# A change to a kernel

A Trainium2 kernel in raw Bass. Each change is traced through the code before it is run; then its result is given, and at the end why.

## The inputs

From the reference program:

~~~python
kernel_name = 'mk_adj_preln_d4_adj_r2_356be4'
~~~

The reference program's inputs, by name, type and shape:

~~~text
x: float32 [2048, 512]
adj: float32 [2048, 2048]
L0_gnn_W_seq: float32 [512, 512]
L0_gnn_a1: float32 [32]
L0_gnn_a2: float32 [32]
L0_gnn_W_out: float32 [512, 512]
L0_gnn_b_out: float32 [512]
L1_gnn_W: float32 [8, 512, 64]
L1_gnn_a1: float32 [8, 64]
L1_gnn_a2: float32 [8, 64]
L1_gnn_W1: float32 [256, 512]
L1_gnn_b1: float32 [256]
L1_gnn_W2: float32 [128, 256]
L1_gnn_b2: float32 [128]
L1_gnn_W3: float32 [256, 128]
L1_gnn_b3: float32 [256]
L1_gnn_W4: float32 [512, 256]
L1_gnn_b4: float32 [512]
L2_gnn_adj_scaling_factor: float32 []
L2_gnn_weight: float32 [512, 512]
L2_gnn_wgt_alpha: float32 []
L2_gnn_act_alpha: float32 []
L2_gnn_act_alpha2: float32 []
~~~

## The kernel

This version passes the check below. Parts that the changes do not touch are left out, as marked.

~~~python
from contextlib import ExitStack, contextmanager
import numpy as np
import concourse.bass as bass
from concourse import mybir
ALU = mybir.AluOpType
ACT = mybir.ActivationFunctionType
AXX = mybir.AxisListType.X
dt = mybir.dt
F32, F16, BF16, U8, I8, I32, FP8 = dt.float32, dt.float16, dt.bfloat16, dt.uint8, dt.int8, dt.int32, dt.float8e4
ds = bass.ds
P = 128
N, D = 2048, 512
NT = N // P
KT = D // P
CH = 4
NC = NT // CH
# ... lines 17 to 22 left out
EPS = 1e-5
# ... lines 24 to 32 left out
        self.sem, self.depth = sem, depth
# ... lines 34 to 39 left out
class Chain:
    def __init__(self, eng, sem, start=0):
        self.eng, self.sem, self.count = eng, sem, start
    def __call__(self, ins):
        ins.then_inc(self.sem, 1)
        self.count = self.count + 1
        self.eng.wait_ge(self.sem, self.count)
# ... lines 47 to 56 left out
    def sem(name):
        SEMS.append(nc.alloc_semaphore(name))
        return SEMS[-1]
    return sb, pb, sem
def prepare(nc, k):
    H = k.heads[0]
    with ExitStack() as ctx:
        sb, pb, sem = scope(nc, ctx)
# ... lines 65 to 82 left out
        stats, stats_in, ln, sd_made = (sem(f"s_{n}") for n in ("stats", "stats_in", "ln", "sd"))
# ... lines 84 to 127 left out
        def _(dve):
            def statistics(t):
                dve.wait_ge(x_in[t // CH], 16)
                dve.bn_stats(k.bn6[:, t, :], k.X[:, t, :]).then_inc(stats, 1)
# ... lines 132 to 148 left out
            def norm(c):
                chunk_norm(dve, k, c, stats, stats_in, Chain(dve, ln, CHUNK_LN * c), sd_made)
# ... lines 151 to 153 left out
            norm(0)
# ... lines 155 to 163 left out
            for t in range(NT):
# ... lines 165 to 174 left out
                if c + 1 < NC and s == 1:
                    norm(c + 1)
# ... lines 177 to 180 left out
            dve.tensor_scalar(k.ecol[:, NT:2 * NT], k.ecol[:, 0:NT], -1.0, 1.0, ALU.mult, ALU.add)
        @block.scalar
        def _(act):
            def root(c):
                cs = slice(CH * c, CH * c + CH)
                act.wait_ge(ln, CHUNK_LN * c + 1)
                act.activation(k.sd[:, cs], k.rv[:, cs], ACT.Sqrt).then_inc(sd_made, 1)
                act.wait_ge(ln, CHUNK_LN * (c + 1))
            def normed(t):
                if t % CH == 0:
                    root(t // CH)
                if t >= 2:
                    act.wait_ge(h_turned, t - 1)
                act.activation(h[t % 2][:], k.X[:, t, :], ACT.Relu, bias=k.nmr[:, t:t + 1], scale=k.rstd[:, t:t + 1]).then_inc(h_made, 1)
            def straight(t):
                act.wait_ge(adj_in[t % CH], 16 * (t // CH) + 16)
                if t >= 2:
                    act.wait_ge(a8_out[t % 2], 16 * (t // 2))
                act.activation(a8[t % 2][:], stage[t % CH][:], ACT.Copy, scale=EDGE, accum_out=k.rowcnt[:, t:t + 1]).then_inc(a8_made, 1)
            def values(t):
                act.wait_ge(v_done, t + 1)
                act.activation(k.V[:, t, :], psV[t % 2][:], ACT.Copy).then_inc(v_taken, 1)
            for t in range(2):
                normed(t)
            for t in range(NT):
                if t + 2 < NT:
                    normed(t + 2)
                straight(t)
                values(t)
        @block.tensor
        def _(pe):
            def exists(t):
                return not isinstance(t, int) or t < NT
            def before(t, lag):
                return not isinstance(t, int) or t >= lag
            def turn(t, s):
                pe.wait_ge(h_made, t + 1)
                if before(t, 1):
                    pe.wait_ge(hT_made, t)
                for f in range(KT):
                    last = pe.transpose(psT[:, f, :], h[s % 2][:, f * P:(f + 1) * P], k.ident[:])
                last.then_inc(h_turned, 1)
            def chunk(c):
                for s in range(CH):
                    t = CH * c + s
                    b = s % 2
                    if exists(t + 1):
                        turn(t + 1, s + 1)
                    pe.wait_ge(hT_made, t + 1)
                    if before(t, 2):
                        pe.wait_ge(v_taken, t - 1)
                    for f in range(KT):
                        last = pe.matmul(psV[b][:], hT[b][:, f, :], w[:, f, :], start=(f == 0), stop=(f == KT - 1))
                    last.then_inc(v_done, 1)
                    pe.wait_ge(ab_made, t + 1)
                    if before(t, 2):
                        pe.wait_ge(a_taken, t - 1)
                    for j in range(NT):
                        last = pe.transpose(ps_a[:, b, j, :], ab[b][:, j * P:(j + 1) * P], k.identb[:])
                    last.then_inc(a_turned, 1)
                    if isinstance(t, int) and t == 0:
                        pe.wait_ge(folded, 3)
                    if before(t, 1):
                        pe.wait_ge(r_taken, t)
                    for f in range(KT):
                        last = pe.matmul(psR[0:64, :], k.wab[:, 0, f, :], hT[b][:, f, :], start=(f == 0), stop=(f == KT - 1))
                    last.then_inc(r_done, 1)
            pe.wait_ge(consts, 3)
            pe.wait_ge(wl_in, 48)
            turn(0, 0)
            chunk(0)
            with pe.Fori(1, NC - 1) as c:
                chunk(c)
            chunk(NC - 1)
CHUNK_LN = 7
def chunk_norm(dve, k, c, stats, stats_in, did, sd_made, scale=None):
    cs = slice(CH * c, CH * c + CH)
    rs, nm = k.rstd[:, cs], k.nmr[:, cs]
    dve.wait_ge(stats, CH * c + CH)
    for t in range(CH * c, CH * c + CH):
        last = dve.bn_aggr(k.mv[:, t, :], k.bn6[:, t, :])
    last.then_inc(stats_in, 1)
    dve.wait_ge(stats_in, c + 1)
    did(dve.tensor_scalar(k.rv[:, cs], k.mv[:, cs, 1], EPS, None, ALU.add))
    dve.wait_ge(sd_made, c + 1)
    did(dve.reciprocal(rs, k.sd[:, cs]))
    newton(dve, did, rs, k.rv[:, cs], k.sd[:, cs])
    if scale is not None:
        did(dve.tensor_tensor(rs, rs, scale, ALU.mult))
    did(dve.scalar_tensor_tensor(nm, k.mv[:, cs, 0], -1.0, rs, ALU.mult, ALU.mult))
def fold(dve, k, i, j, prod):
    H = k.heads[i]
# ... lines 273 to 294 stand in the diff
        sb, pb, sem = scope(nc, ctx)
        w = k.w1
        h = [sb(f"ph{i}_{s}", [P, D], F32) for s in range(2)]
        hT = [sb(f"phT{i}_{s}", [P, KT, CW], F32) for s in range(2)]
        hs = sb(f"phs{i}", [P, NC, KT], F32)
        hb = sb(f"phb{i}", [P, KT, P], F32)
        psT = [pb(f"ppsT{i}_{s}", [P, KT, P]) for s in range(2)]
        psV = [pb(f"ppsV{i}_{s}", [P, D]) for s in range(2)]
        psR = [pb(f"ppsR{i}_{s}", [P, CW]) for s in range(2)]
        h_ready, v_ready, r_ready, m_ready = (sem(f"p{n}{i}") for n in ("h_ready", "v_ready", "r_ready", "m_ready"))
        s_ms = sem(f"p_ms{i}")
        t_done = sem(f"p_turned{i}")
        hT_taken, v_taken, r_taken = Ring(sem(f"p_hT{i}"), 2), Ring(sem(f"p_v{i}"), 2), Ring(sem(f"p_r{i}"), 2)
        S8 = [sb(f"S8_{s}", [P, N], U8) for s in range(CH)]
        I4 = sb("I4", [P, P], FP8)
        junk = sb("junk", [P, N], BF16)
        dsum = sb("dsum", [P, 1], F32)
        s8_in, s8_out = ([sem(f"{n}{s}") for s in range(CH)] for n in ("s8_in", "s8_out"))
        s8_sum, s8_diag, s8_deg, i4 = sem("s8_sum"), sem("s8_diag"), sem("s8_deg"), sem("i4")
        deg_moved = sem("deg_moved")
        AT = [sb(f"AT_{s}", [P, N], U8) for s in range(CH)]
        act_passed = sem(f"p_act_passed{i}")
        block = ctx.enter_context(nc.Block())
        @block.sync
        def _(sp):
            def both(c, s):
                sp.dma_start(S8[s][:], k.a8_dram[ds(CW * c + P * s, P), :]).then_inc(s8_in[s], 16)
                sp.dma_start(AT[s][:], k.at8_dram[:, ds(CH * c + s, 1), :].rearrange("p t n -> p (t n)")).then_inc(s8_in[s], 16)
            for s in range(CH):
                both(0, s)
            with sp.Fori(0, NC - 1) as c:
                for s in range(CH):
                    sp.wait_ge(s8_diag, 4 * c + (s + 1))
                    sp.dma_start(k.s8_dram[ds(CW * c + P * s, P), :], S8[s][:]).then_inc(s8_out[s], 16)
                for s in range(CH):
                    sp.wait_ge(s8_out[s], 16 * c + 16)
                    sp.wait_ge(s8_deg, 4 * c + (s + 1))
                    both(c + 1, s)
            for s in range(CH):
                sp.wait_ge(s8_diag, NT - CH + s + 1)
                sp.dma_start(k.s8_dram[N - CW + P * s:N - CW + P * (s + 1), :], S8[s][:]).then_inc(s8_out[s], 16)
            for s in range(CH):
                sp.wait_ge(s8_out[s], 16 * NC)
        @block.scalar
        def _(act):
            v_taken.fill(act)
            def norm_to(t, b):
                if not (isinstance(t, int) and t < 2):
                    act.wait_ge(t_done, t - 1)
                    passed(act, act_passed)
                act.activation(h[b][:], k.X[:, ds(t, 1), :].rearrange("p t n -> p (t n)"), ACT.Relu,
                               bias=k.nmr[:, ds(t, 1)], scale=k.rstd[:, ds(t, 1)]).then_inc(h_ready, 1)
            def values(t, b):
                act.wait_ge(v_ready, t + 1)
                act.activation(k.V[:, ds(t, 1), :].rearrange("p t n -> p (t n)"), psV[b][:], ACT.Copy).then_inc(v_taken.sem, 1)
            def degrees(t, s):
                act.wait_ge(s8_diag, t + 1)
                if not (isinstance(t, int) and t == 0):
                    act.wait_ge(deg_moved, t)
                passed(act, act_passed)
                act.activation(junk[:], S8[s][:].bitcast(FP8), ACT.Copy, accum_out=dsum[:]).then_inc(s8_deg, 1)
                act.wait_ge(s8_deg, t + 1)
                passed(act, act_passed)
                act.activation(k.deg[:, ds(t, 1)], dsum[:], ACT.Copy).then_inc(deg_moved, 1)
            def chunk(c):
                for s in range(CH):
                    t = CH * c + s
                    if not (isinstance(c, int) and c == NC - 1 and s >= 2):
                        norm_to(t + 2, s % 2)
                    if not (isinstance(c, int) and c == 0 and s == 0):
                        degrees(t - 1, (s - 1) % CH)
                    values(t, s % 2)
            for t in range(2):
                norm_to(t, t)
            for c in range(NC):
                chunk(c)
            degrees(NT - 1, CH - 1)
        @block.vector
        def _(dve):
            hT_taken.fill(dve)
# ... lines 375 to 377 left out
            def symmetric(c, s):
# ... lines 379 to 382 left out
                dve.tensor_tensor(a, a, AT[s][:].bitcast(FP8), ALU.add, saturate=False).then_inc(s8_sum, 1)
                dve.wait_ge(s8_sum, t + 1)
                dve.tensor_tensor(b, b, I4[:], ALU.add, saturate=False).then_inc(s8_diag, 1)
            def chunk(c, b):
# ... lines 387 to 397 left out
                dve.tensor_reduce(hs[:, ds(c, 1), :].rearrange("p c k -> p (c k)"), hT[b][:], AXX, ALU.add).then_inc(s_ms, 1)
# ... lines 399 to 404 left out
            dve.tensor_tensor(hs[:, 0:2, :], hs[:, 0:2, :], hs[:, 2:4, :], ALU.add).then_inc(s_ms, 1)
            dve.wait_ge(s_ms, NC + 1)
            dve.tensor_tensor(hs[:, 0, :], hs[:, 0, :], hs[:, 1, :], ALU.add).then_inc(s_ms, 1)
# ... lines 408 to 444 left out
def factors(nc, k, i):
    H = k.heads[i]
    POOL_TILES = 5
    with ExitStack() as ctx:
        sb, pb, sem = scope(nc, ctx)
# ... lines 450 to 467 left out
        def _(dve):
# ... lines 469 to 481 left out
            did = Chain(dve, s_step)
            did(dve.tensor_tensor(tb[:], psB[:], mxb[:].to_broadcast([P, NT, H]), ALU.subtract))
            did(dve.tensor_tensor(t0[:], psA[:], mxb[:].to_broadcast([P, NT, H]), ALU.add))
# ... lines 485 to 499 left out
        def _(pool):
            if i == 0:
# ... lines 502 to 504 left out
                pool.tensor_tensor(AT[:, NT - n:NT], AT[:, NT - n:NT], E.to_broadcast([P, n, N // 4]), ALU.add)
# ... lines 506 to 529 left out
def attend(nc, k, i):
# ... lines 531 to 540 left out
    with ExitStack() as ctx:
        sb, pb, sem = scope(nc, ctx)
# ... lines 543 to 554 left out
        act_cmp, dve_cmp, cut, pos_dve, pos_pool = (sem(f"{n}{i}") for n in ("act_cmp", "dve_cmp", "cut", "pos_dve", "pos_pool"))
# ... lines 556 to 621 left out
        def _(dve):
# ... lines 623 to 629 left out
            def step(n, j, h, head):
# ... lines 631 to 633 left out
                def cutting(g):
                    sl = slice(g * GT, (g + 1) * GT)
# ... lines 636 to 638 left out
                def complement(g):
                    if g not in k.comp_dve[i]:
                        return
                    sl = slice(g * GT, (g + 1) * GT)
# ... lines 643 to 666 left out
                if running(n, 2) and not k.merge_on_pool[i]:
                    out_ps.over(dve, G * (n - 2) + G - 1)
                    r = raw[u][:].rearrange("p t s l w -> p (t s) l w")
                    dve.scalar_tensor_tensor(r[:, :, 0, :], r[:, :, 1, :], 1.0 / LO, r[:, :, 0, :], ALU.mult,
                                             ALU.add).then_inc(merged, 1)
            def invert(n):
# ... lines 673 to 675 left out
                dve.reciprocal(inv[:], tot[:, :, DH:W]).then_inc(inverted, 1)
# ... lines 677 to 679 left out
        def _(pool):
# ... lines 681 to 691 left out
            def step(n, j, h, head):
                u = j % U
                v = 1 - u
                if running(n, 3):
                    prev = head - 1 - v
                    r = raw[v]
                    if k.merge_on_pool[i]:
# ... lines 699 to 703 left out
                        pool.tensor_tensor(q[:, :, 0, :], q[:, :, 0, :], q[:, :, 1, :], ALU.add).then_inc(merged, 1)
# ... lines 705 to 710 left out
                    pool.tensor_tensor(tot[:], r[:, :, 0, 0, :], r[:, :, 1, 0, :], ALU.add).then_inc(summed, 1)
                if u == 1 and running(n) and h:
                    rest(head + 1, 1 - j // 2)
                for g in k.on_pool[i]:
                    if running(n):
                        sl = slice(g * GT, (g + 1) * GT)
                        q = cg.index(g) * GT
                        pool.wait_ge(cut, G * n + g + 1)
                        pool.tensor_tensor(pos[u][:].bitcast(I32)[:, q:q + GT],
                                           k.AT8[:].bitcast(I32)[:, sl, u * HW // 4:(u + 1) * HW // 4],
                                           neg[u][:].bitcast(I32)[:, sl], ALU.add).then_inc(pos_pool, 1)
# ... lines 722 to 773 left out
def finish0(nc, k):
    with ExitStack() as ctx:
        sb, pb, sem = scope(nc, ctx)
# ... lines 777 to 786 left out
        o_copied, t_done, p_done, z_made, m_made, x_made, st_made = (
# ... lines 788 to 791 left out
        w1_in, multiplied, stats_in, ln, sd_made = (sem(f"o_{n}") for n in ("w1_in", "multiplied", "stats_in", "ln", "sd"))
# ... lines 793 to 864 left out
        def _(act):
# ... lines 866 to 871 left out
            def chunk(c, first):
                for s in range(CH):
                    t = 4 * c + s
                    act.wait_ge(t_done, t + 1)
                    if not (first and s < 2):
                        act.wait_ge(p_done, t - 1)
                    act.activation(oT[s % 2][:], psT[s % 2][:], ACT.Copy).then_inc(oT_taken.sem, 1)
                    if t >= 2:
                        expo(t - 2)
                    if c and s == 2:
                        root(c - 1)
                    if (c, s) == (1, 3):
                        act.wait_ge(wsteps, 2)
                        act.activation(sq[:], wflat, ACT.Square, accum_out=st[:, 2:3]).then_inc(wsq, 1)
                    if (c, s) == (2, 2):
                        act.wait_ge(wsteps, 3)
                        act.activation(st[:, 4:5], st[:, 3:4], ACT.Sqrt).then_inc(wroot, 1)
            def root(c):
                cs = slice(CH * c, CH * c + CH)
                act.wait_ge(ln, CHUNK_LN * c + 1)
                act.activation(k.sd[:, cs], k.rv[:, cs], ACT.Sqrt).then_inc(sd_made, 1)
            for c in range(NC):
                chunk(c, c == 0)
            for t in range(NT - 2, NT):
                expo(t)
            root(NC - 1)
        @block.vector
        def _(dve):
            dve.wait_ge(w_in, 32)
            def exponent(t):
                b = t % 2
                dve.wait_ge(p_done, t + 1)
                if t >= 2:
                    dve.wait_ge(x_made, t - 1)
                dve.tensor_tensor(z[b][:], psO[b][:], bias[:], ALU.add).then_inc(z_made, 1)
                dve.wait_ge(z_made, t + 1)
                dve.tensor_scalar(e[b][:], z[b][:], 0.0, None, ALU.min).then_inc(m_made, 1)
            def tile(t):
                b = t % 2
                e_taken.over(dve, t)
                dve.scalar_tensor_tensor(z[b][:], z[b][:], 0.0, e[b][:], ALU.max, ALU.add).then_inc(r_made, 1)
                dve.wait_ge(r_made, t + 1)
                dve.wait_ge(x_in[t // CH], 16)
                dve.scalar_tensor_tensor(k.X[:, t, :], z[b][:], -1.0, k.X[:, t, :], ALU.add, ALU.add).then_inc(x_made, 1)
                dve.wait_ge(x_made, t + 1)
                dve.bn_stats(k.bn6[:, t, :], k.X[:, t, :]).then_inc(st_made, 1)
            def norm(c):
                chunk_norm(dve, k, c, st_made, stats_in, Chain(dve, ln, CHUNK_LN * c), sd_made)
            quantise = Chain(dve, wsteps)
            exponent(0)
            def weight_sum():
                dve.wait_ge(w2_in, 16)
                dve.tensor_reduce(st[:, 0:1], wflat, AXX, ALU.add).then_inc(wsum, 1)
            def weight_centred():
                dve.wait_ge(wtot, 1)
                quantise(dve.tensor_scalar(st[:, 1:2], psW[:, 0:1], 1.0 / (D * D), None, ALU.mult))
                quantise(dve.tensor_scalar(wflat, wflat, st[:, 1:2], None, ALU.subtract))
            def weight_variance():
                dve.wait_ge(wtot, 2)
                quantise(dve.tensor_scalar(st[:, 3:4], psW[:, 1:2], 1.0 / (D * D - 1), None, ALU.mult))
            def weight_scaled():
                dve.wait_ge(wroot, 1)
                quantise(dve.reciprocal(st[:, 5:6], st[:, 4:5]))
                quantise(dve.reciprocal(st[:, 6:7], k.scal[:, 1:2]))
                quantise(dve.tensor_scalar(wflat, wflat, st[:, 5:6], st[:, 6:7], ALU.mult, ALU.mult))
                quantise(dve.tensor_scalar(wflat, wflat, 1.0, -1.0, ALU.min, ALU.max))
            def weight_rounded():
                quantise(dve.tensor_scalar(wflat, wflat, 7.0, MAGIC, ALU.mult, ALU.add))
                quantise(dve.tensor_scalar(k.wq[:].rearrange("p k n -> p (k n)"), wflat, -MAGIC, None, ALU.add))
            def folded(j):
                dve.wait_ge(multiplied, j + 1)
                fold(dve, k, 1, j, prod[j])
            weight = {(0, 1): weight_sum, (1, 0): weight_centred, (2, 0): weight_variance, (2, 1): lambda: folded(0),
                      (2, 2): weight_scaled, (2, 3): weight_rounded, (3, 1): lambda: folded(1)}
            for c in range(NC):
                for s in range(CH):
                    if CH * c + s + 1 < NT:
                        exponent(CH * c + s + 1)
                    tile(CH * c + s)
                    if c and s == 0:
                        norm(c - 1)
# ... lines 953 to 962 stand in the diff
        w1 = sb("m_w1", [P, 4, 256], F32)
        w2 = sb("w2", [P, 2, P], F32)
        w3 = sb("w3", [P, 256], F32)
        w4 = sb("w4", [P, 2, D], F32)
        b1, b2, b3 = sb("b1", [P, 2], F32), sb("b2", [P, 1], F32), sb("b3", [P, 2], F32)
        b4 = sb("b4", [P, D], F32)
        st = [sb(f"m_st{s}", [P, D], F32) for s in range(2)]
        e = [sb(f"m_e{s}", [P, D], F32) for s in range(2)]
        en = [sb(f"m_en{s}", [P, D], F32) for s in range(2)]
        eT = [sb(f"m_eT{b}", [P, KT, CW], F32) for b in range(2)]
        o1 = sb("m_o1", [P, 2, CW], F32)
        o2 = sb("m_o2", [P, CW], F32)
        o3 = sb("m_o3", [P, 2, CW], F32)
        z = sb("m_z", [P, D], F32)
        psT = [pb(f"m_psT{s}", [P, KT, P]) for s in range(2)]
        psM = [pb(f"m_psM{s}", [P, CW]) for s in range(2)]
        psO = [pb(f"m_psO{s}", [P, D]) for s in range(CH)]
# ... lines 980 to 985 stand in the diff
        STEPS = 3
        @block.sync
        def _(sp):
            for dst, src in ((w1[:], k.m_w1.rearrange("(k p) n -> p k n", p=P)), (w2[:], k.m_w2.rearrange("(k p) n -> p k n", p=P)),
                             (w3[:], k.m_w3), (w4[:], k.m_w4.rearrange("(k p) n -> p k n", p=P)), (b1[:], k.m_b1),
                             (b2[:], k.m_b2), (b3[:], k.m_b3), (b4[:], k.m_b4.unsqueeze(0).to_broadcast([P, D]))):
                sp.dma_start(dst, src).then_inc(w_in, 16)
            sp.dma_start(k.X[:], k.x1_dram[:].rearrange("(t p) n -> p t n", p=P)).then_inc(x_in, 16)
            sp.dma_start(k.AT8[:], k.at8_dram).then_inc(at8_in, 16)
            sp.wait_ge(at8_in, 16)
        @block.vector
        def _(dve):
            def exponent(t):
                did = Chain(dve, steps, STEPS * t)
                a, q = st[t % 2][:], e[t % 2][:]
                if t >= 2:
                    dve.wait_ge(en_made, t - 1)
                did(dve.tensor_scalar(a, k.V[:, t, :], k.ecol[:, NT + t:NT + t + 1], None, ALU.mult))
                did(dve.scalar_tensor_tensor(a, k.meanV[:], k.ecol[:, t:t + 1], a, ALU.mult, ALU.add))
                did(dve.tensor_scalar(q, a, 0.0, None, ALU.min))
            def encode(t):
                dve.wait_ge(e_made, t + 1)
                if t >= 2:
                    dve.wait_ge(t_done, t - 1)
                dve.scalar_tensor_tensor(en[t % 2][:], st[t % 2][:], 0.0, e[t % 2][:], ALU.max, ALU.add).then_inc(en_made, 1)
            def out(t):
                x = k.X[:, t, :]
                dve.wait_ge(p_done, t + 1)
                dve.tensor_tensor(z[:], psO[t % CH][:], b4[:], ALU.add).then_inc(z_made, 1)
                dve.wait_ge(z_made, t + 1)
# ... lines 1016 to 1021 stand in the diff
                    dve.wait_ge(x_in, 16)
                for s in range(CH + 1):
                    t = CH * c + s
                    if c < NC and s < CH:
                        exponent(t)
                    if c < NC and s:
# ... lines 1028 to 1034 stand in the diff
                act.wait_ge(steps, STEPS * (t + 1))
                act.activation(e[t % 2][:], e[t % 2][:], ACT.Exp).then_inc(e_made, 1)
            def turned(t):
# ... lines 1038 to 1043 stand in the diff
                                 (o3[:, 0, :], b3[:, 0:1]), (o3[:, 1, :], b3[:, 1:2]))[r]
                    act.wait_ge(layer, RELUS * c + r + 1)
                    act.activation(dst, psM[(r + 1) % 2][:] if r > 1 else psM[r][:], ACT.Relu, bias=bias).then_inc(relu, 1)
            for c in range(-1, NC):
                t = CH * (c + 1)
                following = c + 1 < NC
                if following:
                    expo(t)
                    expo(t + 1)
                for rs, s in (((0, 1), 0), ((2,), 1), ((3, 4), 2)):
                    if c == 0 and s == 0:
# ... lines 1055 to 1066 stand in the diff
                if t >= NT:
                    return
                pe.wait_ge(en_made, t + 1)
                if t >= 2:
                    pe.wait_ge(eT_made, t - 1)
                for f in range(KT):
                    last = pe.transpose(psT[t % 2][:, f, :], en[t % 2][:, f * P:(f + 1) * P], k.ident[:])
                last.then_inc(t_done, 1)
            for t in range(CH):
                turn(t)
            pe.wait_ge(w_in, 128)
            for c in range(NC):
                pe.wait_ge(eT_made, CH * c + CH)
                if c:
                    pe.wait_ge(relu, RELUS * c)
                for r in range(2):
                    for f in range(4):
                        last = pe.matmul(psM[r][:], w1[:, f, r * P:(r + 1) * P], eT[c % 2][:, f, :], start=(f == 0), stop=(f == 3))
                    last.then_inc(layer, 1)
                turn(CH * c + CH)
                pe.wait_ge(relu, RELUS * c + 2)
                for f in range(2):
                    last = pe.matmul(psM[1][:], w2[:, f, :], o1[:, f, :], start=(f == 0), stop=(f == 1))
                last.then_inc(layer, 1)
                turn(CH * c + CH + 1)
                pe.wait_ge(relu, RELUS * c + 3)
                for r in range(2):
                    pe.matmul(psM[r][:], w3[:, r * P:(r + 1) * P], o2[:], start=True, stop=True).then_inc(layer, 1)
                turn(CH * c + CH + 2)
                pe.wait_ge(relu, RELUS * c + 5)
                for s in range(CH):
                    t = CH * c + s
                    if c:
                        pe.wait_ge(z_made, t - 3)
                    for f in range(2):
                        last = pe.matmul(psO[s][:], o3[:, f, s * P:(s + 1) * P], w4[:, f, :], start=(f == 0), stop=(f == 1))
                    last.then_inc(p_done, 1)
                turn(CH * c + CH + 3)
def support(nc, k):
    AHEAD = 2
    with ExitStack() as ctx:
        sb, pb, sem = scope(nc, ctx)
        h = [sb(f"q_h{s}", [P, D], F32) for s in range(CH)]
        xq = [sb(f"q_x{s}", [P, D], BF16) for s in range(CH)]
        qT = [sb(f"q_T{s}", [P, KT, P], BF16) for s in range(2)]
# ... lines 1112 to 1118 stand in the diff
        block = ctx.enter_context(nc.Block())
        def chunks(eng, chunk):
            chunk(0)
            with eng.Fori(1, NC - 1) as c:
                chunk(c)
            chunk(NC - 1)
        def exists(t):
            return not isinstance(t, int) or t < NT
        def before(t, lag):
# ... lines 1128 to 1134 stand in the diff
            did(dve.tensor_scalar(sc[:, 4:5], sc[:, 2:3], 1.0 / 15, None, ALU.mult))
            did(dve.tensor_scalar(sc[:, 5:6], sc[:, 1:2], 1.0 / 7, None, ALU.mult))
            did(dve.tensor_scalar(sc[:, 6:7], sc[:, 3:4], 1.0 / 15, None, ALU.mult))
            did(dve.tensor_tensor(sc[:, 4:5], sc[:, 4:5], sc[:, 5:6], ALU.mult))
            def cap(t, s):
                dve.wait_ge(h_ready, t + 1)
                dve.tensor_scalar(h[s][:], h[s][:], sc[:, 10:11], 1.0, ALU.mult, ALU.min).then_inc(h_capped, 1)
            def integer(t, s):
                dve.wait_ge(h_rounded, t + 1)
                if before(t, CH):
                    dve.wait_ge(t_done, t - (CH - 1))
                dve.tensor_scalar(xq[s][:], h[s][:], -MAGIC, None, ALU.add).then_inc(x_ready, 1)
            def quantise(t, s):
                a = y[s % 2][:]
                did = Chain(dve, y_steps, 2 * t)
                dve.wait_ge(y_made, t + 1)
                did(dve.tensor_scalar(a, a, sc[:, 11:12], 1.0, ALU.mult, ALU.min))
                did(dve.tensor_scalar(a, a, 15.0, MAGIC, ALU.mult, ALU.add))
                dve.tensor_scalar(k.Q[:, ds(t, 1), :].rearrange("p t n -> p (t n)"), a, -MAGIC, None, ALU.add).then_inc(q_made, 1)
            def chunk(c):
                for s in range(CH):
                    t = CH * c + s
                    if before(t, 2):
                        quantise(t - 2, s)
                    if exists(t + AHEAD):
                        integer(t + AHEAD, (s + AHEAD) % CH)
                    if exists(t + AHEAD + 1):
                        cap(t + AHEAD + 1, (s + AHEAD + 1) % CH)
            for t in range(AHEAD + 1):
                cap(t, t)
            for t in range(AHEAD):
                integer(t, t)
            chunks(dve, chunk)
            for t in range(NT - 2, NT):
                quantise(t, t % CH)
        @block.gpsimd
        def _(pool):
            def chunk(c):
                for s in range(CH):
                    t = CH * c + s
                    pool.wait_ge(h_capped, t + 1)
                    passed(pool, pool_passed)
                    pool.tensor_scalar(h[s][:], h[s][:], 15.0, MAGIC, ALU.mult, ALU.add).then_inc(h_rounded, 1)
# ... lines 1178 to 1185 stand in the diff
                    passed(act, act_passed)
                act.activation(h[s][:], k.X[:, ds(t, 1), :].rearrange("p t n -> p (t n)"), ACT.Relu,
                               bias=k.nmr[:, ds(t, 1)], scale=k.rstd[:, ds(t, 1)]).then_inc(h_ready, 1)
            def turned(t, s):
                act.wait_ge(t_done, t + 1)
                if before(t, 2):
                    act.wait_ge(s_done, t - 1)
                act.activation(qT[s % 2][:], psT[s % 2][:, :, 0:P], ACT.Copy).then_inc(qT_made, 1)
            def rectified(t, s):
                act.wait_ge(s_done, t + 1)
                if before(t, 2):
                    act.wait_ge(q_made, t - 1)
                act.activation(y[s % 2][:], psS[s % 2][:], ACT.Relu, scale=k.scal[:, 4:5]).then_inc(y_made, 1)
            def chunk(c):
                for s in range(CH):
                    t = CH * c + s
                    if before(t, 2):
                        rectified(t - 2, s)
                    if exists(t + AHEAD + 1):
                        norm(t + AHEAD + 1, (s + AHEAD + 1) % CH)
                    turned(t, s)
            for t in range(AHEAD + 1):
                norm(t, t)
            act.wait_ge(s_sc, 5)
            chunks(act, chunk)
            for t in range(NT - 2, NT):
                rectified(t, t % CH)
        @block.tensor
        def _(pe):
            def turn(t, s):
                pe.wait_ge(x_ready, t + 1)
                if before(t, 2):
                    pe.wait_ge(qT_made, t - 1)
                for f in range(KT):
                    last = pe.transpose(psT[s % 2][:, f, 0:P], xq[s][:, f * P:(f + 1) * P], k.identb[:])
                last.then_inc(t_done, 1)
            def chunk(c):
                for s in range(CH):
                    t = CH * c + s
                    if exists(t + 1):
                        turn(t + 1, (s + 1) % CH)
                    pe.wait_ge(qT_made, t + 1)
                    if before(t, 2):
                        pe.wait_ge(y_made, t - 1)
                    for f in range(KT):
                        last = pe.matmul(psS[s % 2][:], qT[s % 2][:, f, :], k.wq[:, f, :], start=(f == 0), stop=(f == KT - 1))
                    last.then_inc(s_done, 1)
            turn(0, 0)
            chunks(pe, chunk)
ZS = 1024.0
YS = 32.0
def propagate(nc, k):
    with ExitStack() as ctx:
        sb, pb, sem = scope(nc, ctx)
        S8 = sb("S8", [P, NT, N], U8)
        Z = k.V[:].bitcast(F16).rearrange("p t (m n) -> p t m n", m=2)
        Y = sb("Y", [P, NT, 2, D], F16)
        col = [sb(f"col{s}", [P, NT, P], U8) for s in range(2)]
        zf = [sb(f"l_z{s}", [P, D], F32) for s in range(CH)]
        dinv, dt_, dm, fac = (sb(f"l_{n}", [P, NT], F32) for n in ("dinv", "dtmp", "dzs", "dys"))
        zero_if = sb("l_guard", [P, NT], F32)
        ps = pb("l_ps", [P, 8, BANK])
        a_in = [sem(f"l_a_in{q}") for q in range(4)]
        names = ("deg_steps", "col", "prod", "stats", "ln", "sd", "z", "zhi", "zlo", "taken")
        deg_steps, c_made, p_done, stats, ln, sd_made, z_made, z_hi, z_lo, taken = (sem(f"l_{n}") for n in names)
        s_out, root, s_scal, stats_in, pe_passed = (sem(f"l_{n}") for n in ("out", "root", "scal", "stats_in", "pe_passed"))
        block = ctx.enter_context(nc.Block())
        LNS = CHUNK_LN + 1
        @block.sync
        def _(sp):
            for q in range(4):
                sp.dma_start(S8[:, 4 * q:4 * q + 4, :], k.s8_dram[q * CW:(q + 1) * CW, :].rearrange("(t p) n -> p t n", p=P)).then_inc(a_in[q], 16)
            with sp.Fori(0, NT) as t:
                sp.wait_ge(taken, 2 * NT + t + 1)
                sp.dma_start(k.out[ds(P * t, P), :], k.X[:, ds(t, 1), :].rearrange("p t n -> p (t n)")).then_inc(s_out, 16)
            sp.wait_ge(s_out, 16 * NT)
        def flat(x, t):
            return x[:, ds(t, 1)].rearrange("p t n -> p (t n)")
        @block.gpsimd
        def _(pool):
# ... lines 1266 to 1321 left out
        def _(act):
            act.wait_ge(deg_steps, 2)
            act.activation(dt_[:], dinv[:], ACT.Sqrt).then_inc(root, 1)
            for c in range(NC):
                cs = slice(CH * c, CH * c + CH)
                act.wait_ge(ln, LNS * c + 1)
                act.activation(k.sd[:, cs], k.rv[:, cs], ACT.Sqrt).then_inc(sd_made, 1)
                act.wait_ge(ln, LNS * c + LNS)
                for s in range(CH):
# ... lines 1331 to 1333 left out
                    act.activation(zf[s][:], k.X[:, t, :], ACT.Relu, bias=k.nmr[:, t:t + 1], scale=k.rstd[:, t:t + 1]).then_inc(z_made, 1)
                    act.activation(Z[:, t, 0, :], k.X[:, t, :], ACT.Relu, bias=k.nmr[:, t:t + 1], scale=k.rstd[:, t:t + 1]).then_inc(z_hi, 1)
# ... lines 1336 to 1340 left out
        def _(dve):
            did = Chain(dve, deg_steps)
            did(dve.tensor_scalar(dinv[:], k.deg[:], 0.25, 1e-30, ALU.mult, ALU.max))
            did(dve.tensor_scalar(zero_if[:], k.deg[:], 0.0, None, ALU.is_gt))
            dve.wait_ge(root, 1)
            did(dve.tensor_copy(k.deg[:], dinv[:]))
            did(dve.reciprocal(dinv[:], dt_[:]))
            newton(dve, did, dinv[:], k.deg[:], dt_[:])
# ... lines 1349 to 1351 left out
            s_fac = Chain(dve, s_scal)
            s_fac(dve.tensor_scalar(k.scal[:, 7:8], k.scal[:, 8:9], 0.5, k.scal[:, 0:1], ALU.mult, ALU.mult))
            s_fac(dve.tensor_tensor(k.scal[:, 7:8], k.scal[:, 7:8], k.scal[:, 6:7], ALU.mult))
            def residual(t):
                dve.wait_ge(p_done, t + 1)
                dve.scalar_tensor_tensor(k.X[:, t, :], ps[:, t % 8, :], k.scal[:, 7:8], k.X[:, t, :], ALU.mult, ALU.add).then_inc(taken, 1)
                dve.wait_ge(taken, t + 1)
                dve.bn_stats(k.bn6[:, t, :], k.X[:, t, :]).then_inc(stats, 1)
            def norm(c):
                chunk_norm(dve, k, c, stats, stats_in, Chain(dve, ln, LNS * c), sd_made, dm[:, CH * c:CH * c + CH])
# ... lines 1362 to 1365 left out
            for c in range(NC):
# ... lines 1367 to 1371 left out
                norm(c)
# ... lines 1373 to 1381 left out
            with every(dve, 0, NT, 2) as t:
                for s in range(2):
                    x = flat(k.X, t + s)
                    dve.wait_ge(p_done, 2 * NT + t + (s + 1))
                    dve.scalar_tensor_tensor(x, ps[:, s, :], 0.5 / YS, x, ALU.mult, ALU.add).then_inc(taken, 1)
# ... lines 1387 to 1390 left out
def program(nc, args, out):
# ... lines 1392 to 1412 left out
    with ExitStack() as ctx:
        sb, pb, sem = scope(nc, ctx)
# ... lines 1415 to 1423 left out
        k.bn6 = sb("bn6", [P, NT, 6], F32)
        k.mv = sb("mv", [P, NT, 2], F32)
        k.rv, k.sd, k.rstd, k.nmr = (sb(n, [P, NT], F32) for n in ("rv", "sd", "rstd", "nmr"))
# ... lines 1427 to 1476 left out
~~~

## The check

Each version is built for the chip and then run in the instruction-level simulator with its race detector on. The run must end, and the outputs must be finite and agree with the reference within bounds. A version can fail by a data race, a semaphore race, a deadlock, NaN or inf, wrong values, a read of memory that it has not written, or a refusal by the build. The simulator fills memory that was never written with NaN and refuses most reads of bytes that still belong to an earlier tile.

## Change 1, to the kernel above

~~~diff
--- before.py
+++ after.py
@@ -273,22 +273,11 @@
     for f in range(KT):
         last = dve.tensor_reduce(k.wab[:, i, f, 32 * j:32 * j + H], prod[:, f, :].rearrange("p (h d) -> p h d", h=H), AXX, ALU.add)
     return last
-def ln_finish(k, act, dve, s_var, s_sd, did=None):
-    if act is not None:
-        act.wait_ge(s_var, 1)
-        act.activation(k.sd[:], k.rv[:], ACT.Sqrt).then_inc(s_sd, 1)
-        return
-    dve.tensor_scalar(k.rv[:], k.mv[:, :, 1], EPS, None, ALU.add).then_inc(s_var, 1)
-    dve.wait_ge(s_sd, 1)
-    did(dve.reciprocal(k.rstd[:], k.sd[:]))
-    newton(dve, did, k.rstd[:], k.rv[:], k.sd[:])
-    did(dve.scalar_tensor_tensor(k.nmr[:], k.mv[:, :, 0], -1.0, k.rstd[:], ALU.mult, ALU.mult))
 def newton(dve, did, r, v, tmp):
     did(dve.tensor_tensor(tmp, r, r, ALU.mult))
     did(dve.tensor_tensor(tmp, tmp, v, ALU.mult))
     did(dve.tensor_scalar(tmp, tmp, -0.5, 1.5, ALU.mult, ALU.add))
     did(dve.tensor_tensor(r, r, tmp, ALU.mult))
-LN_STEPS = 6
 def project(nc, k, i):
     H = k.heads[i]
     with ExitStack() as ctx:
@@ -953,10 +942,6 @@
                     if (c, s) in weight:
                         weight[c, s]()
             norm(NC - 1)
-def aggregate(dve, k, st_made):
-    dve.wait_ge(st_made, NT)
-    for t in range(NT):
-        dve.bn_aggr(k.mv[:, t, :], k.bn6[:, t, :])
 def finish1(nc, k):
     with ExitStack() as ctx:
         sb, pb, sem = scope(nc, ctx)
@@ -980,6 +965,7 @@
         w_in, x_in, st_made, x_made = sem("m_w_in"), sem("m_x_in"), sem("m_stats"), sem("m_x")
         steps, e_made, en_made, t_done = sem("m_steps"), sem("m_exp"), sem("m_enc"), sem("m_turned")
         layer, relu, p_done, z_made = sem("m_layer"), sem("m_relu"), sem("m_product"), sem("m_z")
+        stats_in, ln, sd_made = sem("m_stats_in"), sem("m_ln"), sem("m_sd")
         eT_made, at8_in = sem("m_eT_made"), sem("m_at8_in")
         block = ctx.enter_context(nc.Block())
         RELUS = 5
@@ -1016,6 +1002,8 @@
                 dve.tensor_tensor(x, x, z[:], ALU.add).then_inc(x_made, 1)
                 dve.wait_ge(x_made, t + 1)
                 dve.bn_stats(k.bn6[:, t, :], x).then_inc(st_made, 1)
+            def norm(c):
+                chunk_norm(dve, k, c, st_made, stats_in, Chain(dve, ln, CHUNK_LN * c), sd_made)
             for c in range(NC + 2):
                 if c == 2:
                     dve.wait_ge(w_in, 128)
@@ -1028,7 +1016,9 @@
                         encode(t - 1)
                     if c >= 2 and s:
                         out(t - 1 - 2 * CH)
-            aggregate(dve, k, st_made)
+                    if c >= 3 and s == 1:
+                        norm(c - 3)
+            norm(NC - 1)
         @block.scalar
         def _(act):
             def expo(t):
@@ -1038,6 +1028,10 @@
                 s = t % CH
                 act.wait_ge(t_done, t + 1)
                 act.activation(eT[t // CH % 2][:, :, s * P:(s + 1) * P], psT[s % 2][:], ACT.Copy, bias=-1.0).then_inc(eT_made, 1)
+            def root(c):
+                cs = slice(CH * c, CH * c + CH)
+                act.wait_ge(ln, CHUNK_LN * c + 1)
+                act.activation(k.sd[:, cs], k.rv[:, cs], ACT.Sqrt).then_inc(sd_made, 1)
             def relus(c, rs):
                 for r in rs:
                     dst, bias = ((o1[:, 0, :], b1[:, 0:1]), (o1[:, 1, :], b1[:, 1:2]), (o2[:], b2[:]),
@@ -1055,12 +1049,16 @@
                         act.wait_ge(w_in, 128)
                     if c >= 0:
                         relus(c, rs)
+                    if c >= 2 and s == 0:
+                        root(c - 2)
                     if following:
                         turned(t + s)
                         if s < 2:
                             expo(t + s + 2)
                 if following:
                     turned(t + 3)
+            for c in range(NC - 2, NC):
+                root(c)
         @block.tensor
         def _(pe):
             def turn(t):
@@ -1112,7 +1110,7 @@
         y = [sb(f"q_y{s}", [P, D], F32) for s in range(2)]
         psT = [pb(f"q_psT{s}", [P, KT, 2 * P], BF16) for s in range(2)]
         psS = [pb(f"q_psS{s}", [P, D]) for s in range(2)]
-        s_var, s_sd, s_ln, s_sc = sem("q_var"), sem("q_sd"), sem("q_ln"), sem("q_scalars")
+        s_sc = sem("q_scalars")
         h_ready, h_capped, h_rounded, x_ready, t_done, s_done, y_made, y_steps, q_made = (
             sem(f"q_{n}") for n in ("h", "h_capped", "h_rounded", "x", "turned", "support", "y", "y_steps", "made"))
         qT_made, pool_passed, act_passed = sem("q_T_made"), sem("q_pool_passed"), sem("q_act_passed")
@@ -1128,7 +1126,6 @@
             return not isinstance(t, int) or t >= lag
         @block.vector
         def _(dve):
-            ln_finish(k, None, dve, s_var, s_sd, Chain(dve, s_ln))
             did = Chain(dve, s_sc)
             sc = k.scal
             did(dve.reciprocal(sc[:, 8:12], sc[:, 0:4]))
@@ -1178,8 +1175,6 @@
             chunks(pool, chunk)
         @block.scalar
         def _(act):
-            ln_finish(k, act, None, s_var, s_sd)
-            act.wait_ge(s_ln, LN_STEPS)
             def norm(t, s):
                 if before(t, CH):
                     act.wait_ge(x_ready, t - (CH - 1))
~~~

### Trace

1. The diff in order.
 - Module level: `ln_finish` and `LN_STEPS = 6` are removed; `newton` stays.
 - `aggregate` is removed.
 - `finish1` gains semaphores `stats_in`, `ln`, `sd_made`, named "m_stats_in", "m_ln", "m_sd".
 - DVE in `finish1`: new `norm(c)` calls `chunk_norm`, touching `k.bn6`, `k.mv`, `k.rv`, `k.sd`, `k.rstd`, `k.nmr`. It is called at `c >= 3 and s == 1` for `c - 3`, then `norm(NC - 1)` after the loop, in place of `aggregate`.
 - ACT in `finish1`: new `root(c)`, called at `c >= 2 and s == 0` for `c - 2`, then for NC-2 and NC-1 after the loop.
 - `support`: semaphores `s_var`, `s_sd`, `s_ln` go, and both `ln_finish` calls go with ACT's `s_ln` wait.

2. Coverage. NC = 4. The DVE loop has c = 0..5. `norm(c - 3)` at c = 3, 4, 5 gives norm 0, 1, 2, and the tail gives 3. The ACT loop has c = -1..3; roots at c = 2, 3 are 0, 1, and the tail gives 2, 3. Each runs once, in rising order on both engines, so `sd_made` reaches 1, 2, 3, 4 in step with `dve.wait_ge(sd_made, c + 1)`.

3. Counts on `ln`. With `scale=None`, `chunk_norm` calls `did` for: add EPS (1), reciprocal (1), newton (4), `nm` (1). That is 7 = `CHUNK_LN`. The Chain starts at 7c, so chunk 0 leaves 7, chunk 1 leaves 14, chunk 3 leaves 28. `root(c)` waits for 7c+1: 1, 8, 15, 22. Each is met only by the EPS add of that chunk. Could a different increment meet it? Only DVE increments `ln`, and each one is followed by DVE's own wait for the count, so none can.

4. Are the statistics there before `norm(c)`? At DVE c = 2, s = 1..4, `out(t - 1 - 2 * CH)` is out(0..3). At c = 3, s = 1 it is out(4), then norm(0), which waits `stats >= 4`. `bn_stats(...).then_inc(st_made, 1)` has been issued five times. At c = 4, out(8) precedes norm(1), wait 8; at c = 5, out(12) precedes norm(2), wait 12; the tail follows out(15), wait 16. The vector queue is strict FIFO, and the wait on `stats` covers the same-engine read that the Trainium skill (VectorE page) warns a DRAIN does not make safe. Four `bn_aggr` write separate rows of `k.mv`, the last increments `stats_in`, and DVE waits for c+1 before reading them.

5. Does DVE stalled in norm(0) on `sd_made >= 1` block ACT's way to root(0)? ACT at c = 2 runs expo(12), expo(13), relus(2, (0, 1)), root(0).
 - expo(12) and expo(13) wait `steps` 39 and 42. DVE issued exponent(12) at c = 3, s = 0 and exponent(13) at c = 3, s = 1, ahead of norm(0).
 - relus(2, 0) and relus(2, 1) wait `layer` 11 and 12. PE at c = 2 needs `eT_made` 12 and `relu` 10. `relu` 10 comes from ACT's c = 1. `eT_made` 12 is turned(11), which needs `t_done` 12, that is turn(11) at the end of PE c = 1.
 - turn(11) waits `en_made` 12, from encode(11) at DVE c = 2, s = 4. PE's c = 1 output products for t = 4..7 wait `z_made` 1..4, from out(0..3) at DVE c = 2. All precede norm(0).

6. Does DVE get to norm(0) without root(0)? In c = 3, s = 1, encode(12) waits `e_made` 13 (expo(12), before root(0)) and `t_done` 11 (turn(10), PE c = 1). out(4) waits `p_done` 5, the first product of PE c = 1, which needs `relu` 10 and `z_made` 1. None lies behind root(0). Then the EPS add raises `ln` to 1, root(0) runs and `sd_made` becomes 1. The first meeting closes on both sides.

7. The middle meeting: norm(1) at DVE c = 4, s = 1, after out(8); root(1) at ACT c = 3 after relus(3, (0, 1)). out(8) waits `p_done` 9: PE c = 2 needs `relu` 15, from relus(2, (3, 4)) at ACT c = 2, and `z_made` 5, from out(4). ACT's relus(3, 0..1) wait `layer` 16 and 17, so PE must end c = 2: product t = 11 waits `z_made` 8, out(7) at DVE c = 3, s = 4; turn(15) waits `en_made` 16, encode(15) in the same trip. All precede norm(1), so nothing circles.

8. Correction to a number in step 7: relus(3, 0) waits `RELUS * 3 + 1` = 16 and relus(3, 1) waits 17. Those are produced at the head of PE c = 3, which needs `eT_made` 16 and `relu` 15; turned(15) and relus(2, 4) both stand at ACT c = 2. The finding is unchanged.

9. The last meetings. norm(2) follows out(12), needing `p_done` 13: PE c = 3 waits `relu` 20, from relus(3, (3, 4)), which stand in ACT's loop before the tail root(2). ACT passes root(1) first, waiting `ln` 8, supplied by norm(1) before out(9). Product t = 12 waits `z_made` 9, out(8), ahead of norm(1); t = 13..15 wait 10..12, from out(9..11) at c = 4. norm(3) and root(3) come after all else. No hang is found.

10. Memory accesses of the new work. `root(c)` reads `k.rv[:, cs]` after its write and writes `k.sd[:, cs]`, which DVE reads only after `sd_made`. Then newton uses `k.sd[:, cs]` as scratch. Can root(c+1) collide with it? It owns four other columns, and waits for 7(c+1)+1 besides. Operands are SBUF F32 `[P, 4]`, so no PSUM bank is touched. `X`, `z`, `st`, `e`, `en` are not named by `root` or by `norm`.

11. `support`. ACT's `norm(t, s)` reads `k.rstd` and `k.nmr`, formerly after `s_ln`. Who orders them now? The writer is DVE in `finish1`, and every `did` waits for its own completion up to `ln` 28 before DVE leaves that block; the phase boundary then separates it from `support`. The `X` writes are waited on through `x_made`. `project` consumes the norms of `finish0` across the same kind of boundary, with the Block's end as orderer. The surviving Chain on `s_sc` counts reciprocal plus four = 5, matching `act.wait_ge(s_sc, 5)`.

12. Removed names: printed lines hold no further call of `ln_finish`, `aggregate`, `LN_STEPS`, `s_var` or `s_sd`. Semaphores allocated in total: three more, three fewer. The new names collide with none printed; "m_stats" differs from "m_stats_in". SBUF growth is zero.

13. Arithmetic. The old path applied EPS, sqrt, reciprocal, one newton step and the product with -mean on 16 columns; the new one applies the same operations on 4 at a time, so values should match.

14. Forecast: no fault survives. The riskiest new access is the DVE wait on `sd_made` in mid-loop with ACT's root(0) behind relus(2, (0, 1)). It is closed by encode(11) and out(3) being issued at DVE c = 2 and exponent(13) ahead of norm(0). The version should pass.

Verdict before the run: it passes the check (chance of passing: 94 in 100).

### Result

The version passed the check.

## Why change 1 passed

A near version deadlocked:

~~~text
DeadlockException: Deadlock detected!
simulate(): machine quiescent with 23 timeline(s) still parked — deadlock:
  core 0 I-8332: parked on SemWait { wait: SyncWait { sync_type: semaphore, id: 114, ant_name: Some("m_sd"), wait_mode: sem_ge_imm, wait_value: Some(1), wait_reg: None }, receive_overhead_ns: 7 }
  core 0 I-8578: parked on SemWait { wait: SyncWait { sync_type: semaphore, id: 104, ant_name: Some("m_steps"), wait_mode: sem_ge_imm, wait_value: Some(45), wait_reg: None }, receive_overhead_ns: 8 }
[cut]
~~~

From that version to this one:

~~~diff
--- before.py
+++ after.py
@@ -1050,4 +1050,6 @@
                     if c >= 0:
                         relus(c, rs)
+                    if c >= 2 and s == 0:
+                        root(c - 2)
                     if following:
                         turned(t + s)
@@ -1056,6 +1058,4 @@
                 if following:
                     turned(t + 3)
-                if c >= 2:
-                    root(c - 2)
             for c in range(NC - 2, NC):
                 root(c)
~~~

The riskiest place is the first meeting of the two engines. DVE at c = 3, s = 1 runs `norm(c - 3)`, which stops at `dve.wait_ge(sd_made, c + 1)`, value 1, until ACT runs `root(0)`. DVE issues `exponent(14)` only at s = 2, behind that stop.

ACT must therefore reach `root(0)` without needing `exponent(14)`. At c = 2 it runs `expo(12)`, `expo(13)` and `relus(2, (0, 1))`, then `root(c - 2)` under `if c >= 2 and s == 0:`. Those wait for `steps` 39 and 42 and `layer` 11 and 12, all obtainable from DVE work issued before `norm(0)` stops. Only afterwards does `expo(t + s + 2)` become `expo(14)`, whose wait is `STEPS * (t + 1)` = 45.

The near version placed `root(c - 2)` after `turned(t + 3)`, behind `expo(14)`. Its message shows I-8332 parked on "m_sd" at 1 and I-8578 on "m_steps" at 45. These match DVE in `norm(0)` and ACT in `expo(14)`, each needing what the other has yet to issue.

The deciding rule comes from the code and the message: an in-order queue stopped at a wait cannot supply increments from its later instructions. The simulator pass is no chip result; the chip was not run.

The trace in hindsight. Steps 5 and 6 decided it: they list what stands before `root(0)` on ACT and before `norm(0)` on DVE and find no cycle. They do not name `expo(14)`, the wait that would close one.

Step 8 is false in "Correction to a number in step 7": step 7 already gave 16 and 17, so nothing changed. Other recounts hold: `ln` waits 1, 8, 15, 22; product 11 waits `z_made` 8; `relu` 20 at the last trip.

Step 11's order between phases and step 12's absence of name collisions rest partly on left-out lines. The pass shows the program built and ended, with values in bounds and no race reported in this run.

To carry over. When a late pass is interleaved into a pipelined loop on two in-order engines, check that the first new cross-engine wait can be met without any instruction queued behind it, including the other engine's prefetches ahead of the signal.
